# A change to a kernel

A Trainium2 kernel in raw Bass for eight cores. Each change is traced through the code before it is run; then its result is given, and at the end why.

## The inputs

The reference program's inputs, by name, type and shape, before any split over the cores:

~~~text
x: float32 [16, 256, 128]
ctx_1024: float32 [16, 64, 128]
mask_BxS2_bf0: bool [16, 64]
mask_BxS2_bk0: bool [16, 64]
g_xattn: float32 [2]
g_ffn: float32 [2]
L0_xattn_Wq: float32 [128, 128]
L0_xattn_bq: float32 [128]
L0_xattn_Wk: float32 [128, 128]
L0_xattn_bk: float32 [128]
L0_xattn_Wv: float32 [128, 128]
L0_xattn_bv: float32 [128]
L0_xattn_Wo: float32 [128, 128]
L0_xattn_bo: float32 [128]
L0_ffn_router_w: float32 [128, 4]
L0_ffn_router_b: float32 [4]
L0_ffn_w1: float32 [4, 128, 512]
L0_ffn_w3: float32 [4, 128, 512]
L0_ffn_w2: float32 [4, 512, 128]
L1_xattn_ln_x_w: float32 [128]
L1_xattn_ln_x_b: float32 [128]
L1_xattn_ln_l_w: float32 [128]
L1_xattn_ln_l_b: float32 [128]
L1_xattn_Wq: float32 [128, 512]
L1_xattn_Wkv: float32 [128, 1024]
L1_xattn_q_scale: float32 [64]
L1_xattn_k_scale: float32 [64]
L1_xattn_Wo: float32 [512, 128]
L1_xattn_ln_o_w: float32 [128]
L1_xattn_ln_o_b: float32 [128]
L1_ffn_Wg: float32 [8, 128]
L1_ffn_routing_bias: float32 [8]
L1_ffn_W1: float32 [8, 341, 128]
L1_ffn_W2: float32 [8, 341, 128]
L1_ffn_W3: float32 [8, 128, 341]
L1_ffn_Ws1: float32 [341, 128]
L1_ffn_Ws2: float32 [341, 128]
L1_ffn_Ws3: float32 [128, 341]
~~~

## The kernel

This version passes the check below. Parts that the changes do not touch are left out, as marked.

~~~python
from contextlib import ExitStack
import concourse.bass as bass
import numpy as np
from concourse import mybir
F32 = mybir.dt.float32
F32R = mybir.dt.float32r
I32 = mybir.dt.int32
U8 = mybir.dt.uint8
ACT = mybir.ActivationFunctionType
ALU = mybir.AluOpType
AX = mybir.AxisListType
P = 128
NCORES = 8
NB, NT, NCTX = 16 // NCORES, 256, 64
TOK, CTX = NB * NT, NB * NCTX
TILES = TOK // P
H0, C0 = 16, 8
H1, C1 = 8, 64
INNER = H1 * C1
KEYS = NT + NCTX
# ... lines 21 to 25 left out
LN_EPS = 1e-5
# ... lines 27 to 34 left out
class Layer:
    def __init__(self, name, experts, hidden, routed, top, g):
# ... lines 37 to 43 left out
        self.units = -(-self.hidden // P)
        self.width = [min(P, self.hidden - u * P) for u in range(self.units)]
        self.pattern, self.patterns = [], []
        for u in range(self.units):
            owners = [self.order[u * P + i][0] for i in range(self.width[u])]
            if self.shared and set(owners) == {0}:
                self.pattern.append(None)
                continue
# ... lines 52 to 55 left out
        self.gated = [u for u in range(self.units) if self.pattern[u] is not None]
    def gated_through(self, u):
        return sum(v <= u for v in self.gated)
    def spreads_at(self, u):
        return [p for p, v in enumerate(self.first_unit) if max(v, GATES_IN + 1) == u]
    @property
    def cols(self):
        return 2 * self.hidden + self.units * P
    def at(self, u):
        return u * 3 * P
    def unit_cols(self, u):
        return 2 * self.width[u] + P
# ... lines 68 to 76 stand in the diff
SEL_COLS = (len(L0.patterns) + len(L1.patterns)) * P
SEL_ROWS = P
WA_COLS = 3 * INNER
def pieces(cols, step):
    return [(at, min(step, cols - at)) for at in range(0, cols, step)]
def by_units(L, n):
    return [(L.at(u), sum(L.unit_cols(v) for v in range(u, min(u + n, L.units)))) for u in range(0, L.units, n)]
W0_UNITS, W1_UNITS = 2, 3
W0_PIECES, WA_PIECES, W1_PIECES = by_units(L0, W0_UNITS), pieces(WA_COLS, WA_COLS // 2), by_units(L1, W1_UNITS)
W0_EARLY, W0_NEXT, W1_IN_L0, W1_IN_START = 11, 4, 5, 5
def constants():
    inv = (1.0 / np.float32(10000.0) ** (np.arange(0, C0, 2, dtype=np.float32) / C0)).astype(np.float32)
    t = np.arange(NT, dtype=np.float32)[:, None] * inv[None, :]
# ... lines 90 to 93 left out
    scale = np.float32(C0 ** -0.5)
    rope = np.concatenate([cos[:, :NCTX], sin[:, :NCTX], cos[:, QPOS:] * scale, sin[:, QPOS:] * scale], 1)
    eye = np.eye(P, dtype=np.float32)
# ... lines 97 to 102 left out
    for L in (L0, L1):
# ... lines 104 to 153 left out
def build(nc, ins, out):
    ctx = ExitStack()
    ds = bass.ds
    with ctx:
        def sb(name, shape, dt=F32, scope=ctx):
            return scope.enter_context(nc.sbuf_tensor(name, shape, dt))
# ... lines 160 to 162 left out
        eye = sb("eye", [P, P])
# ... lines 164 to 170 left out
        stat, mv = sb("stat", [P, TILES, 6]), sb("mv", [P, TILES, 2])
        rs, nmr = sb("rs", [P, 3, TILES]), sb("nmr", [P, TILES])
# ... lines 173 to 175 left out
        g2 = sb("g2", [P, TILES, P], F32R)
# ... lines 177 to 185 left out
        act_t = sb("act_t", [P, 2, TOK], scope=scope_b)
# ... lines 187 to 192 left out
        gT = sb("gT", [P, TOK], F32R, scope=scope_b)
# ... lines 194 to 219 left out
        lat32 = sb("lat32", [P, TOK], scope=scope_c)
        kv_hi, kv_lo = (sb(n, [P, TOK], F32R, scope=scope_c) for n in ("kv_hi", "kv_lo"))
# ... lines 222 to 237 left out
        bank = [ctx.enter_context(nc.psum_tensor(f"bank{i}", [P, 512], F32)) for i in range(8)]
# ... lines 239 to 241 left out
        def col(name):
            k = FIRST["cols"][0] + COLS.index(name)
            return first[:, k:k + 1]
# ... lines 245 to 261 left out
        r_given, r_made = sem("variances_given"), sem("inverse_roots_made")
# ... lines 263 to 272 left out
        c_xn, c_xn1, c_lat, c_t, c_tl, c_hi, c_lo, c_proj, c_qk, c_sq, c_ss, c_v, c_rq, c_kcn, c_kn, c_turned, c_tq, c_tk = (
# ... lines 274 to 276 left out
        c_s, c_sm, c_nb, c_exp, c_rd, c_pn, c_pt, c_p0, c_p1, c_p2, c_pv, c_o, c_y, c_yd = (sem(n) for n in (
            "c_scores", "c_masked", "c_bias", "c_exp", "c_sum_reciprocals", "c_p_normed", "c_p_turned", "c_pT0",
            "c_pT1", "c_pT2", "c_pv", "c_oT", "c_y", "c_y_read"))
        class FfnSems:
            def __init__(self, L):
                self.rows, self.turned, self.x_hi, self.x_lo, self.logits, self.shifted, self.gate_exp, self.gates, \
                    self.gates_turned, self.gT, self.up, self.silu, self.h, self.gated, self.hi, self.lo, self.down, \
                    self.spread, self.y_read, self.y_turned, self.x = (sem(f"{L.name}_{n}") for n in (
                        "rows", "turned", "x_hi", "x_lo", "logits", "shifted", "gate_exp", "gates", "gates_turned",
# ... lines 286 to 305 stand in the diff
        QK_TILES = [w for w in WORK if w[0] == "p" and w[1] != "v"]
        V_TILES = [w for w in WORK if w[0] == "p" and w[1] == "v"]
        TQ, TK = [w for w in WORK if w[0] == "tq"], [w for w in WORK if w[0] in ("tc", "tk")]
        TURNS = [w for w in WORK if w[0] in ("tq", "tc", "tk")]
        PROJECTED = [w for w in WORK if w[0] == "p"]
        KEPT = [w for w in QK_TILES if w not in START[:2]]
        def read_of(w):
            if w[0] == "p":
                return (c_v, V_TILES.index(w) + 1) if w[1] == "v" else (c_sq, QK_TILES.index(w) + 1)
# ... lines 315 to 317 left out
        def bank_of(w):
            return bank[START_BANK[w] if w in START else 5 + REST.index(w) % 2]
        def sum_at(kind, t):
            return 1 + 4 * (t // 2) + 2 * (kind == "k") + t % 2
        SLOTS = NB * 4
        AHEAD = 2
        PT_BANKS = (2, 3, 7)
        N_BANKS, L_BANKS = (7, 3), (1, 3)
        SCORE_BANKS = {(m, t): {(0, 1): (2, 7), (1, 0): (4, 3)}.get((m, t), (0, 1)) for m in range(SLOTS) for t in range(2)}
        MIDDLE_BY_ACT = SLOTS - 2
# ... lines 328 to 331 left out
        def _(sp):
# ... lines 333 to 336 left out
            for n, (at, width) in enumerate(W0_PIECES):
# ... lines 338 to 346 left out
                sp.dma_start(w0_raw[:, at:at + width], ins["w0"][:, at:at + width]).then_inc(w0_loaded[n], 16)
            sp.dma_start(wo1[:, :, :], ins["wo1"]).then_inc(late_loaded, 16)
            for n, (at, width) in enumerate(WA_PIECES):
                sp.dma_start(wa_raw[:, at:at + width], ins["wa"][:, at:at + width]).then_inc(wa_loaded[n], 16)
            for n, (at, width) in enumerate(W1_PIECES):
                sp.dma_start(w1_raw[:, at:at + width], ins["w1"][:, at:at + width]).then_inc(w1_loaded[n], 16)
# ... lines 353 to 358 left out
        def _(pool):
# ... lines 360 to 362 left out
            def inverse_root(to, v, n, own_count, mul=1.0, add=LN_EPS, least=None):
                if least is None:
                    ins_ = pool.tensor_scalar(to, v, mul, add, ALU.mult, ALU.add)
                else:
                    ins_ = pool.tensor_scalar(to, v, least, None, ALU.max)
                ins_.then_inc(pool_own, 1)
                pool.wait_ge(pool_own, own_count)
                return pool.tensor_tensor(to, to, minus_half[:, 0:1].to_broadcast([P, n]), ALU.pow)
            def w1_lo_part(u):
                pool.wait_ge(w1_hi_made, u + 1)
                lo_part(w1_raw, w1_hi, w1_lo, L1.at(u), L1.unit_cols(u)).then_inc(w1_lo_made, 1)
# ... lines 374 to 386 left out
            def w0_lo_part(u):
                pool.wait_ge(w0_hi_made, u + 1)
                lo_part(w0_raw, w0_hi, w0_lo, L0.at(u), L0.unit_cols(u)).then_inc(w0_lo_made, 1)
# ... lines 390 to 394 left out
            pool.wait_ge(r_given, 1)
            inverse_root(rs[:, 1, 1:4], mv[:, 1:4, 1], 3, 2).then_inc(r_made, 1)
# ... lines 397 to 399 left out
            pool.tensor_tensor(barred[:, :], barred[:, :], C("barred"), ALU.add).then_inc(pool_own, 1)
# ... lines 401 to 403 left out
            pool.tensor_copy(eye_r[:, :], eye[:, :]).then_inc(a_eye_r, 1)
# ... lines 405 to 420 left out
            pool.wait_ge(r_given, 2)
            inverse_root(rs[:, 1, :], mv[:, :, 1], TILES, 7).then_inc(r_made, 1)
            pool.wait_ge(S_OF[L0.name].rows, 1)
            for u in range(W0_EARLY, W0_EARLY + W0_NEXT):
                w0_lo_part(u)
            pool.wait_ge(S_OF[L0.name].gates, 1)
            for u in range(W0_EARLY + W0_NEXT, L0.units):
# ... lines 428 to 430 left out
            for u in range(L0.units):
                h_low(L0, u)
                if u >= L0.units - W1_IN_L0:
                    w1_lo_part(u - L0.units + W1_IN_L0)
# ... lines 435 to 449 stand in the diff
                    pool.wait_ge(c_rq, 1)
                w1_lo_part(u)
            for m in range(SLOTS):
                for t in range(2):
                    p_normed(m, t)
                for u in rest[m * len(rest) // SLOTS:(m + 1) * len(rest) // SLOTS]:
                    w1_lo_part(u)
            pool.wait_ge(r_given, 5)
            inverse_root(rs[:, 1, 0:2], c_mv[:, :, 1], 2, 12).then_inc(r_made, 1)
            pool.wait_ge(r_given, 6)
            inverse_root(rs[:, 1, 2:4], mv[:, 2:4, 1], 2, 13).then_inc(r_made, 1)
            for u in range(L1.units):
                h_low(L1, u)
        @block.tensor
        def _(pe):
            def keep_clock_up(n, spare=wo1[:, :, :], to=0, parts=4):
                for _ in range(n):
                    pe.matmul(bank[to][:, 0:parts * P], eye[:, :], spare[:, 0:parts, :].rearrange("p a b -> p (a b)"),
                              start=True, stop=True)
            def pass_a():
# ... lines 470 to 502 left out
                pe.matmul(bank[5][0:1, 128:256], col("bv"), wA[:, 5, :], start=True, stop=True).then_inc(a_bv, 1)
# ... lines 504 to 506 left out
                pe.transpose(bank[6][:, 256:256 + CTX], ctxr[:, :], eye[:, :]).then_inc(c_ct, 1)
# ... lines 508 to 523 left out
                for k, done in ((0, a_pT0), (1, a_pT1)):
                    pe.wait_ge(done, 1)
# ... lines 526 to 541 left out
            def c_context(n):
                to, w0 = ((bank[C_BANKS[0]], INNER), (bank[C_BANKS[1]], 2 * INNER))[n]
                pe.wait_ge(*((S_OF[L0.name].silu, L0.units - 1), (S_OF[L0.name].h, L0.units - 2))[n])
                for q, (xt, wt) in enumerate(((ctx_hi, wa_hi), (ctx_hi, wa_lo), (ctx_lo, wa_hi))):
                    mm = pe.matmul(to[:, :], xt[:, :], wt[:, w0:w0 + INNER], start=(q == 0), stop=(q == 2))
                mm.then_inc(c_kvc, 1)
            def ffn(L, w_hi, w_lo, split_done):
                S, G = S_OF[L.name], L.gates
                def logits():
                    pe.wait_ge(S.x_lo, 1)
                    r0 = 0 if L is L0 else 2 * E0
                    for t in range(TILES):
                        o, part = t * 2 * L.E, slice(t * P, (t + 1) * P)
                        pe.matmul(bank[X_BANK][:, o:o + 2 * L.E], xs_hi[:, part], rw_r[:, r0:r0 + 2 * L.E],
                                  start=True, stop=False, skip_group_check=True)
                        mm = pe.matmul(bank[X_BANK][:, o:o + L.E], xs_lo[:, part], rw_r[:, r0:r0 + L.E],
                                       start=False, stop=True, skip_group_check=True)
# ... lines 559 to 570 stand in the diff
                    for n, ((to, at), q) in enumerate(steps):
                        if u == 0 and n == 4:
                            logits()
                        wt, xt = ((w_hi, xs_hi), (w_lo, xs_hi), (w_hi, xs_lo))[q]
                        mm = pe.matmul(to[0:w, :], wt[:, at:at + w], xt[:, :], start=(q == 0), stop=(q == 2))
                    mm.then_inc(S.up, 1)
# ... lines 577 to 582 stand in the diff
                        mm = pe.matmul(bank[Y_BANK][:, :], wt[0:w, at:at + P], ht[0:w, u % HS_BUFS, :],
                                       start=(u == 0 and q == 0), stop=(u == L.units - 1 and q == 2))
                    mm.then_inc(S.down, 1)
                if L is L0:
                    pe.wait_ge(a_rows, 1)
                pe.wait_ge(S.rows, 1)
                for t in range(TILES):
                    mm = pe.transpose(bank[X_BANK][:, t * P:(t + 1) * P], xn[:, t, :], eye[:, :])
                mm.then_inc(S.turned, 1)
                if L is L0:
                    pe.wait_ge(late_loaded, 16)
                keep_clock_up(1, wo1[:, :, :], A_BANKS[1], 2)
                pe.wait_ge(S.x_hi, 1)
                for u in range(L.units):
                    up(u)
# ... lines 598 to 604 stand in the diff
                            down(v)
                    for p in L.spreads_at(u):
                        pe.wait_ge(S.gT, 1)
                        if L is L0 and p == 0:
                            pe.wait_ge(sel_loaded, 16)
# ... lines 610 to 615 stand in the diff
                for v in range(L.units):
                    if L.down_slot(v) >= L.units:
                        if L is L0 and v >= L.units - 2:
                            c_context(v - L.units + 2)
                        down(v)
                for b in range(NB):
                    pe.wait_ge(S.y_read, b + 1)
                    for t in range(2):
                        a = b * NT + t * P
                        mm = pe.transpose(bank[Y_TURNED[b]][:, t * P:(t + 1) * P], acc[:, a:a + P], eye[:, :])
                    mm.then_inc(S.y_turned, 1)
            def c_work(w):
                to = bank_of(w)
                if w in REST:
                    n = REST.index(w)
                    pe.wait_ge(*(read_of(REST[n - 2]) if n >= 2 else ((c_tk, 3), (c_v, 1))[n]))
                else:
                    free = {("p", "k", 0): (S_OF[L0.name].x, NB), ("p", "v", 0): (c_tq, 1)}
                    if w in free:
                        pe.wait_ge(*free[w])
                if w[0] == "p":
                    _, kind, t = w
                    w0 = {"q": 0, "k": INNER, "v": 2 * INNER}[kind]
                    hi, lo = kv_hi[:, t * P:(t + 1) * P], kv_lo[:, t * P:(t + 1) * P]
                    if w[2] >= 2:
                        pe.wait_ge(c_lo, 2)
                    for q, (xt, wt) in enumerate(((hi, wa_hi), (hi, wa_lo), (lo, wa_hi))):
                        if q == 2 and w in START[:2]:
                            continue
                        mm = pe.matmul(to[:, :], xt, wt[:, w0:w0 + INNER], start=(q == 0), stop=(q == 2))
                    if w not in START[:2]:
                        mm.then_inc(c_proj, 1)
                    return
                _, b, c = w
                if w[0] == "o":
                    pe.wait_ge(c_o, 4 * b + 4)
                    for t in range(2):
                        for g in range(4):
                            mm = pe.matmul(to[:, t * P:(t + 1) * P], ocT[:, b, g, t * P:(t + 1) * P], wo1[:, g, :],
                                           start=(g == 0), stop=(g == 3))
                    mm.then_inc(c_y, 1)
                    return
                if w[0] == "tc":
                    pe.wait_ge(c_kcn, 1)
                    for k in range(4):
                        mm = pe.transpose(to[:, k * P:(k + 1) * P], kc32[:, k * P:(k + 1) * P], eye[:, :])
                else:
                    if w[0] == "tq":
                        pe.wait_ge(c_qk, KEPT.index(("p", "q", 2 * b + 1)) + 1)
                    else:
                        pe.wait_ge(c_kn, 3 if b else 1 + c // 2)
                    from_ = q32 if w[0] == "tq" else k32
                    for k in (0, 1):
                        for t in range(2):
                            mm = pe.transpose(to[:, k * NT + t * P:k * NT + (t + 1) * P],
                                              from_[:, 2 * b + t, (c + k) * P:(c + k + 1) * P], eye[:, :])
                mm.then_inc(c_turned, 1)
            def c_scores(m, t):
                b, g = divmod(m, 4)
                pe.wait_ge(c_tq, TQ.index(("tq", b, g // 2 * 2)) + 1)
                pe.wait_ge(c_tk, TK.index(("tk", b, g // 2 * 2)) + 1)
                if m < AHEAD:
                    if (m, t) == (1, 0):
                        pe.wait_ge(c_lat, 1)
                    if (m, t) == (1, 1):
                        pe.wait_ge(c_sm, 2)
                else:
                    pe.wait_ge(c_sm, 4 * m + 2 * t)
                for half in range(2):
                    part = slice(64 * half, 64 * half + 64)
                    pe.matmul(bank[SCORE_BANKS[m, t][half]][:, 0:KEYS], qcT[part, b, g, t * P:(t + 1) * P], kcT[part, b, g, :],
                              start=True, stop=True).then_inc(c_s, 1)
            def c_turn_p(m, kt):
# ... lines 689 to 695 left out
                at = kt * P if kt < 2 or b == 0 else KEYS - P
                r = P if kt < 2 or b == 1 else NCTX
                for it in range(4):
                    t, half = divmod(it, 2)
                    to = half * NT + t * P
                    mm = pe.transpose(bank[PT_BANKS[kt]][0:r, to:to + P], sc[:, m % 3, it, at:at + r], eye[:, :])
                mm.then_inc(c_pt, 1)
            def c_values(m):
# ... lines 704 to 706 left out
                pe.wait_ge(c_v, V_TILES.index(("p", "v", 2 * b + 1)) + 1)
# ... lines 708 to 718 left out
            def turn_rows(b):
# ... lines 720 to 722 left out
                for to, done in ((N_BANKS[b], c_t), (L_BANKS[b], c_tl)):
                    if done is c_t or to != N_BANKS[b]:
                        for t in range(2):
                            mm = pe.transpose(bank[to][:, t * P:(t + 1) * P], xn[:, 2 * b + t, :], eye[:, :])
                        mm.then_inc(done, 1)
            def pass_c():
                turn_rows(0)
                keep_clock_up(1, parts=2, to=2)
                pe.wait_ge(c_hi, 1)
                for w in START[:2]:
                    c_work(w)
                pe.wait_ge(c_lo, 1)
                for _, _, t in START[:2]:
# ... lines 736 to 738 left out
                for w in START[2:]:
                    c_work(w)
                c_scores(0, 0)
                c_scores(0, 1)
                for w in RAMP:
# ... lines 744 to 767 stand in the diff
            keep_clock_up(4, wA[:, 0:4, :])
            pe.wait_ge(rw_ready, 1)
            pe.wait_ge(c_clo, 1)
            ffn(L0, w0_hi, w0_lo, lambda u: pe.wait_ge(w0_lo_made, u + 1))
            keep_clock_up(4, to=1)
            pass_c()
            keep_clock_up(8)
            ffn(L1, w1_hi, w1_lo, lambda u: pe.wait_ge(w1_lo_made, u + 1))
        @block.scalar
        def _(act):
            def hi_part(raw, hi, at, width):
                return act.copy(hi[:, at:at + width], raw[:, at:at + width])
            def w0_hi_part(u):
                act.wait_ge(w0_loaded[u // W0_UNITS], 16)
                hi_part(w0_raw, w0_hi, L0.at(u), L0.unit_cols(u)).then_inc(w0_hi_made, 1)
            def w1_hi_part(u):
                act.wait_ge(w1_loaded[u // W1_UNITS], 16)
                hi_part(w1_raw, w1_hi, L1.at(u), L1.unit_cols(u)).then_inc(w1_hi_made, 1)
            def pass_a():
# ... lines 787 to 789 left out
                act.dma_start(eye[:, :], ins["eye"]).then_inc(eye_loaded, 16)
# ... lines 791 to 805 left out
                act.activation(omT[:, :], bank[0][:, 0:NB], ACT.Identity, scale=1.0 / NCTX).then_inc(a_mean, 1)
                act.wait_ge(c_ct, 1)
                act.activation(ctx32[:, :], bank[6][:, 256:256 + CTX], ACT.Identity, scale=col("ln_x_w"),
                               bias=col("ln_x_b")).then_inc(c_c32, 1)
                act.wait_ge(a_mean, 2)
                act.copy(om_rows[:, :, :], omT[:, :].unsqueeze(2).to_broadcast([P, NB, P])).then_inc(a_om, 1)
                act.wait_ge(c_c32, 1)
                act.copy(ctx_hi[:, :], ctx32[:, :]).then_inc(c_chi, 1)
                for g in range(4):
                    part = slice(4 * g, 4 * g + 4)
                    act.wait_ge(a_sm, g + 1)
                    act.activation(pr[:, part, :], sm[:, part, :], ACT.Exp).then_inc(a_exp, 1)
# ... lines 818 to 820 left out
                act.copy(pT[:, 0:4, :].rearrange("p a b -> p (a b)"), bank[5][:, :]).then_inc(a_pT0, 1)
                act.copy(oT[:, :, 0:P - NCTX], omT[:, :].unsqueeze(2).to_broadcast([P, NB, P - NCTX])).then_inc(a_ou, 1)
                for u in range(hi_early + 3, L0.units):
                    w0_hi_part(u)
                act.wait_ge(a_nmr, 1)
                for t in (0, 2):
                    ins_ = act.activation(xn[:, t, :], x[:, t, :], ACT.Identity, scale=rs[:, 1, t:t + 1],
                                          bias=nmr[:, t:t + 1])
                ins_.then_inc(a_rows, 1)
            def ffn(L):
                S, E, G = S_OF[L.name], L.E, L.gates
                def silu(u):
                    w = L.width[u]
# ... lines 834 to 840 stand in the diff
                    if L.pattern[u] is not None:
                        act.wait_ge(S.gated, L.gated_through(u))
                    if u >= HS_BUFS:
                        act.wait_ge(S.down, u - HS_BUFS + 1)
                    act.copy(h_hi[0:w, u % HS_BUFS, :], h32[0:w, u % H_BUFS, :]).then_inc(S.hi, 1)
                act.wait_ge(S.turned, 1)
                act.copy(xs_hi[:, :], bank[X_BANK][:, :]).then_inc(S.x_hi, 1)
                if L is L0:
                    for n, piece in enumerate(WA_PIECES):
                        act.wait_ge(wa_loaded[n], 16)
                        hi_part(wa_raw, wa_hi, *piece).then_inc(wa_hi_made, 1)
                act.wait_ge(S.shifted, 1)
                act.activation(gex[:, :, 0:E], lgd[:, :, 0:E], ACT.Exp).then_inc(S.gate_exp, 1)
                for u in range(L.units):
# ... lines 855 to 861 stand in the diff
                    if L is L0:
                        for v in (2 * u - 2, 2 * u - 1):
                            if 0 <= v < L1.units:
                                w1_hi_part(v)
                for v in range(L.units):
                    if L.high_slot(v) >= L.units:
                        h_high(v)
                if L is L0:
                    act.wait_ge(c_kvc, 1)
                    act.activation(sq[:, 1, :], bank[C_BANKS[0]][:, :], ACT.Square).then_inc(c_ctx_read, 1)
                    act.copy(kc32[:, :], bank[C_BANKS[0]][:, :]).then_inc(c_ctx_read, 1)
                    act.activation(warm[:, :], tg[:, 0:1], ACT.Exp)
                act.wait_ge(S.down, L.units)
                for b in range(NB):
                    part = slice(b * NT, (b + 1) * NT)
                    act.copy(acc[:, part], bank[Y_BANK][:, part]).then_inc(S.y_read, 1)
            def c_context_in():
                act.wait_ge(c_kvc, 2)
                act.copy(vc32[:, :], bank[C_BANKS[1]][:, :]).then_inc(c_ctx_read, 1)
# ... lines 881 to 889 stand in the diff
                if n >= 1:
                    act.wait_ge(c_ss, n)
                act.activation(sq[:, n % 2, :], bank_of(w)[:, :], ACT.Square).then_inc(c_sq, 1)
            def c_work(w):
                from_ = bank_of(w)
                if w[0] == "p":
                    _, kind, t = w
                    act.wait_ge(c_proj, PROJECTED.index(w) + 1)
                    if kind == "v":
                        act.copy(v32[:, t, :], from_[:, :]).then_inc(c_v, 1)
                        return
                    act.copy((q32 if kind == "q" else k32)[:, t, :], from_[:, :]).then_inc(c_qk, 1)
                    if w in REST:
                        c_square(w)
                    return
                if w[0] == "o":
                    return
                _, b, c = w
                act.wait_ge(c_turned, TURNS.index(w) + 1)
                if w[0] == "tq":
                    act.copy(qcT[:, b, c:c + 2, :].rearrange("p a b -> p (a b)"), from_[:, :]).then_inc(c_tq, 1)
                elif w[0] == "tc":
                    for k in range(NB):
                        ins_ = act.activation(kcT[:, k, :, NT:KEYS],
                                              from_[:, :].rearrange("p (c j) -> p c j", c=4)[:, :, k * NCTX:(k + 1) * NCTX],
                                              ACT.Copy, scale=qks[:, 0:1])
                    ins_.then_inc(c_tk, 1)
                else:
                    act.activation(kcT[:, b, c:c + 2, 0:NT], from_[:, :].rearrange("p (c j) -> p c j", c=2), ACT.Copy,
                                   scale=qks[:, 0:1]).then_inc(c_tk, 1)
            def c_exps(m, t):
                b, g = divmod(m, 4)
                small = smalls[m % 3]
                act.wait_ge(c_nb, 2 * m + t + 1)
                for it in (2 * t, 2 * t + 1):
                    s_ = sc[:, m % 3, it, :]
                    at = (1 + 4 * b + t) * H1 + 2 * g + it % 2
                    ins_ = act.activation(s_, s_, ACT.Exp, scale=rqb[:, 1, at:at + 1], bias=small[:, 1, it:it + 1],
                                          accum_out=small[:, 2, it:it + 1])
                ins_.then_inc(c_exp, 1)
            def c_p_in(m):
                b = m // 4
                if m >= 2:
                    act.wait_ge(c_pv, m - 1)
                act.wait_ge(c_pt, 3 * m + 1)
                act.copy(pcT[:, m % 2, 0, :], bank[PT_BANKS[0]][:, :]).then_inc(c_p0, 1)
                if m >= MIDDLE_BY_ACT:
                    act.wait_ge(c_pt, 3 * m + 2)
                    act.copy(pcT[:, m % 2, 1, :], bank[PT_BANKS[1]][:, :]).then_inc(c_p1, 1)
                act.wait_ge(c_pt, 3 * m + 3)
                part = slice(NCTX * b, NCTX * (b + 1))
                act.copy(pcT[part, m % 2, 2, :], bank[PT_BANKS[2]][part, :]).then_inc(c_p2, 1)
            def c_o_in(m):
                b, g = divmod(m, 4)
                act.wait_ge(c_pv, m + 1)
                act.copy(ocT[:, b, g, :], bank[4][:, 0:NT]).then_inc(c_o, 1)
            def pass_c():
                c_context_in()
                c_inputs(0)
                act.wait_ge(c_xn, 2)
                for t in (2, 3):
                    ins_ = act.activation(xn[:, t, :], x[:, t, :], ACT.Identity, scale=rs[:, 1, t:t + 1],
                                          bias=nmr[:, t:t + 1])
# ... lines 953 to 962 stand in the diff
                for w in RAMP:
                    c_work(w)
                c_exps(0, 1)
                c_exps(1, 0)
                c_exps(1, 1)
                for m in range(SLOTS):
                    first, second, third = beside(m)
# ... lines 970 to 987 stand in the diff
            ffn(L1)
        @block.vector
        def _(dve):
            done = [0]
            def link(ins_):
                done[0] += 1
                ins_.then_inc(own, 1)
                dve.wait_ge(own, done[0])
            def rsqrt(v, n, mul=1.0, add=LN_EPS, least=None, buf=rs, at=0):
                if least is None:
                    link(dve.tensor_scalar(buf[:, 0, at:at + n], v, mul, add, ALU.mult, ALU.add))
                else:
                    link(dve.tensor_scalar(buf[:, 0, at:at + n], v, least, None, ALU.max))
                a, y, s = (buf[:, k, at:at + n] for k in range(3))
                link(dve.tensor_scalar(y.bitcast(I32), a.bitcast(I32), -0.5, float(MAGIC), ALU.mult, ALU.add))
# ... lines 1003 to 1013 left out
            def row_stats(tiles, given=False):
# ... lines 1015 to 1019 left out
                if given:
                    ins_.then_inc(r_given, 1)
                else:
                    link(ins_)
            def root_made(n, at, count):
                dve.wait_ge(r_made, count)
# ... lines 1026 to 1036 left out
            def pass_a():
                dve.memset(g2[:, :, :].bitcast(F32), 0.0).then_inc(a_zero, 1)
# ... lines 1039 to 1046 left out
                ins_.then_inc(r_given, 1)
# ... lines 1048 to 1068 left out
                dve.tensor_tensor(qT[:, :, :], qr1[:, :, :], qr2[:, :, :], ALU.add).then_inc(a_q, 1)
# ... lines 1070 to 1076 left out
                dve.tensor_tensor(line[:, 2 * P:3 * P], bank[5][0:1, 128:256], line[:, 0:P], ALU.add).then_inc(a_line, 1)
# ... lines 1078 to 1084 left out
                for g in range(4):
                    part = slice(4 * g, 4 * g + 4)
# ... lines 1087 to 1112 left out
                ins_.then_inc(S_OF[L0.name].rows, 1)
            def ffn(L):
                S, E, G, sh = S_OF[L.name], L.E, L.gates, L.shared
                hot = ghot[:, :, sh:sh + E]
                def route():
# ... lines 1118 to 1120 left out
                    bias, tri = ("router_b", "tri0") if L is L0 else ("routing_bias", "tri1")
# ... lines 1122 to 1124 left out
                    dve.tensor_tensor(d, l, gred[:, 0, :].unsqueeze(2).to_broadcast([P, TILES, E]), ALU.subtract)\
                       .then_inc(S.shifted, 1)
# ... lines 1127 to 1133 left out
                    link(dve.tensor_tensor(gt, gt, eq, ALU.add))
                    link(dve.tensor_reduce(hot, gt, AX.X, ALU.add))
# ... lines 1136 to 1138 left out
                    link(dve.tensor_reduce(gred[:, 1, :], hot, AX.X, ALU.add))
# ... lines 1140 to 1142 left out
                        dve.tensor_copy(ghot[:, :, 0:1], tg[:, L.g:L.g + 1].unsqueeze(1).to_broadcast([P, TILES, 1]))
                    link(dve.tensor_tensor(hot, hot, gred[:, 2, :].unsqueeze(2).to_broadcast([P, TILES, E]), ALU.mult))
                    link(dve.tensor_copy(g2[:, :, 0:G], ghot[:, :, 0:G]))
                    dve.tensor_tensor(g2[:, :, G:2 * G], ghot[:, :, 0:G], g2[:, :, 0:G].bitcast(F32), ALU.subtract)\
# ... lines 1147 to 1153 stand in the diff
                    h = h32[0:w, u % H_BUFS, :]
                    if L.pattern[u] is None:
                        ins_ = dve.scalar_tensor_tensor(out=h, in0=a, scalar=tg[0:w, L.g:L.g + 1], in1=b,
                                                        op0=ALU.mult, op1=ALU.mult)
# ... lines 1158 to 1160 left out
                def gate(u):
# ... lines 1162 to 1167 left out
                    dve.tensor_tensor(h, h, bank[G_BANKS[p % 2]][0:w, :], ALU.mult).then_inc(S.gated, 1)
# ... lines 1169 to 1179 left out
                if L is L0:
# ... lines 1181 to 1183 left out
            def residual(L, b):
# ... lines 1185 to 1187 left out
                y = bank[Y_TURNED[b]][:, 0:NT].rearrange("p (t d) -> p t d", t=2)
                dve.tensor_tensor(xs, y, xs, ALU.add).then_inc(S.x, 1)
            def c_setup_all():
                for b in range(NB):
                    dve.memset(key_row[:, b, 0:NT], 0.0)
                    dve.tensor_scalar(key_row[:, b, NT:KEYS], kmask[:, b, :], 1.0, -NEG / 2, ALU.subtract, ALU.mult)
                for k, name in enumerate(("ln_o_w", "ln_o_b")):
                    dve.tensor_scalar(lno[:, k, :], row(name), tg[:, 1:2], None, ALU.mult)
# ... lines 1196 to 1208 stand in the diff
                dve.tensor_reduce(ss[:, n, :], source.rearrange("p (h c) -> p h c", h=H1), AX.X, ALU.add)\
                   .then_inc(c_ss, 1)
            def c_work(w):
                if w[0] == "p" and w[1] != "v":
                    n = QK_TILES.index(w)
                    dve.wait_ge(c_sq, n + 1)
                    c_sum(sum_at(w[1], w[2]), sq[:, n % 2, :])
            def scaled(to, keys, n, h0=0, h1=H1):
                inv = rqb[:, 1, n * H1 + h0:n * H1 + h1].unsqueeze(2).to_broadcast([P, h1 - h0, C1])
                part = slice(h0 * C1, h1 * C1)
                of_heads = lambda a: a[:, part].rearrange("p (h c) -> p h c", c=C1)
                return dve.tensor_tensor(of_heads(to), of_heads(keys), inv, ALU.mult)
            def c_norms(b):
                n0, n1 = (1, 5) if b == 0 else (5, 9)
                dve.wait_ge(c_ss, n1)
                rsqrt(ss[:, n0:n1, :].rearrange("p j h -> p (j h)"), (n1 - n0) * H1, least=1e-24, buf=rqb, at=n0 * H1)
# ... lines 1225 to 1236 left out
            def c_masked(m, t):
                b, g = divmod(m, 4)
                small = smalls[m % 3]
                if m >= 3:
                    dve.wait_ge(c_pt, 3 * (m - 2))
                for half in range(2):
                    it = 2 * t + half
                    dve.wait_ge(c_s, 4 * m + it + 1)
                    dve.tensor_tensor_reduce(sc[:, m % 3, it, :], bank[SCORE_BANKS[m, t][half]][:, 0:KEYS], key_row[:, b, :], 1.0, NEG,
                                             ALU.add, ALU.max, small[:, 0, it:it + 1]).then_inc(c_sm, 1)
                dve.wait_ge(c_sm, 4 * m + 2 * t + 2)
                r = rqb[:, 1, :].rearrange("p (j h) -> p j h", h=H1)[:, 1 + 4 * b + t, 2 * g:2 * g + 2]
                dve.scalar_tensor_tensor(out=small[:, 1, 2 * t:2 * t + 2], in0=small[:, 0, 2 * t:2 * t + 2],
                                         scalar=-1.0, in1=r, op0=ALU.mult, op1=ALU.mult).then_inc(c_nb, 1)
            def c_reciprocals(m, t):
                small = smalls[m % 3]
                part = slice(2 * t, 2 * t + 2)
                dve.wait_ge(c_exp, 2 * m + t + 1)
                dve.reciprocal(small[:, 3, part], small[:, 2, part]).then_inc(c_rd, 1)
            def c_p_in(m):
                if m >= 2:
                    dve.wait_ge(c_pv, m - 1)
                dve.wait_ge(c_pt, 3 * m + 2)
                dve.tensor_copy(pcT[:, m % 2, 1, :], bank[PT_BANKS[1]][:, :]).then_inc(c_p1, 1)
            def c_y_stats(b):
# ... lines 1262 to 1272 left out
                else:
                    ins_.then_inc(r_given, 1)
                    dve.wait_ge(r_given, 5)
# ... lines 1276 to 1280 left out
            def c_add(b):
                r = rsqrt(c_mv[:, :, 1], 2) if b == 0 else root_made(2, 0, 5)
                dve.wait_ge(c_yd, b + 1)
                for t in range(2):
                    ins_ = dve.scalar_tensor_tensor(out=tile(2 * b + t), in0=yn[:, t, :], scalar=r[:, t:t + 1],
                                                    in1=tile(2 * b + t), op0=ALU.mult, op1=ALU.add)
                link(ins_)
                row_stats((2 * b, 2 * b + 1), given=b == 1)
            def pass_c():
                for b in range(NB):
                    residual(L0, b)
                    dve.wait_ge(S_OF[L0.name].x, b + 1)
# ... lines 1293 to 1295 left out
                dve.scalar_tensor_tensor(out=nmr[:, 2:4], in0=mv[:, 2:4, 0], scalar=-1.0, in1=r,
                                         op0=ALU.mult, op1=ALU.mult).then_inc(c_xn, 1)
                c_low(0)
                for w in START[:4]:
# ... lines 1300 to 1332 stand in the diff
                    if m == SLOTS - 2:
                        c_add(0)
                rows_in(slice(0, 2))
                c_y_stats(1)
                c_add(1)
            pass_a()
            ffn(L0)
# ... lines 1340 to 1357 left out
~~~

## The check

Each version is built for the chip and then run in the instruction-level simulator with its race detector on. The run must end, and the outputs must be finite and agree with the reference within bounds. A version can fail by a data race, a semaphore race, a deadlock, NaN or inf, wrong values, a read of memory that it has not written, or a refusal by the build. The simulator fills memory that was never written with NaN and refuses most reads of bytes that still belong to an earlier tile.

## Change 1, to the kernel above

~~~diff
--- before.py
+++ after.py
@@ -68,9 +68,9 @@
     def high_slot(self, u):
         return u + 1 if u < self.gated[0] else max(u + 1, GATES_IN + 2)
     def down_slot(self, u):
-        return u + 3 if u < self.gated[0] else max(u + 3, GATES_IN + 3 + (u - self.gated[0] + 1) // 2)
+        return u + 4 if u < self.gated[0] else max(u + 3, GATES_IN + 3 + (u - self.gated[0] + 1) // 2)
 H_BUFS, HS_BUFS = 6, 4
-GATES_IN = 2
+GATES_IN = 3
 L0 = Layer("f0", E0, F0, E0, K0, 2)
 L1 = Layer("f1", E1 + 1, F1, E1, K1, 3)
 SEL_AT = {L0.name: 0, L1.name: len(L0.patterns) * P}
@@ -286,20 +286,23 @@
                         "gT", "up", "silu", "h", "gated", "hi", "lo", "down", "spread", "y_read",
                         "y_turned", "x"))
         S_OF = {L0.name: FfnSems(L0), L1.name: FfnSems(L1)}
-        A_BANKS, B_BANKS, Y_BANK, X_BANK = (0, 1), (2, 3, 6), 4, 7
+        A_BANKS, B_BANKS, Y_BANK, X_BANK = (1, 0), (3, 2, 6), 4, 7
         G_BANKS = (5, X_BANK)
+        def a_bank(u):
+            return bank[A_BANKS[u] if u < 2 else Y_BANK if u == 2 else A_BANKS[(u + 1) % 2]]
+        def b_bank(u):
+            return bank[B_BANKS[u] if u < 3 else X_BANK if u == 3 else B_BANKS[(u - 1) % 3]]
         Y_TURNED = (X_BANK, 5)
-        C_BANKS = (A_BANKS[L0.units % 2], B_BANKS[(L0.units - 3) % 3])
+        C_BANKS = (A_BANKS[(L0.units + 1) % 2], B_BANKS[(L0.units - 1) % 3])
         START = [("p", "k", 0), ("p", "k", 1), ("p", "q", 0), ("p", "q", 1), ("tq", 0, 0), ("tc", 0, 0), ("tq", 0, 2),
                  ("p", "v", 0), ("tk", 0, 0), ("tk", 0, 2)]
         START_BANK = dict(zip(START, (5, 2, 6, 4, 6, 1, 4, 6, 0, 5)))
         RAMP = [("p", "v", 1)]
         BESIDE_SLOT = {0: ([], [("p", "k", 2), ("p", "k", 3)], []),
                        1: ([], [("p", "q", 2), ("p", "q", 3)], [("tq", 1, 0), ("tq", 1, 2)]),
-                       2: ([], [], [("tk", 1, 0)]),
-                       3: ([], [("tk", 1, 2), ("p", "v", 2), ("p", "v", 3)], []),
+                       2: ([], [("p", "v", 2), ("p", "v", 3)], [("tk", 1, 0), ("tk", 1, 2)]),
                        4: ([], [("o", 0, 0)], [])}
-        LATE_SCORES = (2, 3)
+        EARLY = [("p", "k", 2)]
         END = [("o", 1, 0)]
         REST = RAMP + [w for both in BESIDE_SLOT.values() for part in both for w in part] + END
         WORK = START + REST
@@ -435,15 +438,15 @@
             rest = list(range(W1_IN_L0 + W1_IN_START, L1.units))
             pool.wait_ge(c_ss, 1)
             inverse_root(rqb[:, 1, 0:H1], ss[:, 0, :], H1, 8, least=1e-24).then_inc(pool_own, 1)
+            for b in range(NB):
+                pool.wait_ge(r_given, 3 + b)
+                inverse_root(rs[:, 1, 2 * b:2 * b + 2], mv[:, 2 * b:2 * b + 2, 1], 2, 10 + b, 1.0 + LN_EPS,
+                             LN_EPS * LN_EPS).then_inc(r_made, 1)
             pool.wait_ge(c_ctx_read, 2)
             pool.wait_ge(pool_own, 9)
             keys = kc32[:, :].rearrange("p (h c) -> p h c", h=H1)
             pool.tensor_tensor(keys, keys, rqb[:, 1, 0:H1].unsqueeze(2).to_broadcast([P, H1, C1]), ALU.mult)\
                 .then_inc(c_kcn, 1)
-            for b in range(NB):
-                pool.wait_ge(r_given, 3 + b)
-                inverse_root(rs[:, 1, 2 * b:2 * b + 2], mv[:, 2 * b:2 * b + 2, 1], 2, 10 + b, 1.0 + LN_EPS,
-                             LN_EPS * LN_EPS).then_inc(r_made, 1)
             pool.wait_ge(c_lo, 1)
             for u in range(W1_IN_L0, W1_IN_L0 + W1_IN_START):
                 if u == W1_IN_L0 + 3:
@@ -559,12 +562,14 @@
                     mm.then_inc(S.logits, 1)
                 def up(u):
                     w = L.width[u]
-                    if u >= len(A_BANKS):
-                        pe.wait_ge(S.silu, u - len(A_BANKS) + 1)
-                    if u >= len(B_BANKS):
-                        pe.wait_ge(S.h, u - len(B_BANKS) + 1)
+                    if u >= 3:
+                        pe.wait_ge(S.silu, u - 2 if u < 5 else u - 1)
+                    if u == 3:
+                        pe.wait_ge(S.shifted, 1)
+                    if u >= 4:
+                        pe.wait_ge(S.h, u - 3 if u < 7 else u - 2)
                     split_done(u)
-                    a, b = (bank[A_BANKS[u % 2]], L.at(u)), (bank[B_BANKS[u % 3]], L.at(u) + w)
+                    a, b = (a_bank(u), L.at(u)), (b_bank(u), L.at(u) + w)
                     steps = [(to, q) for to in (a, b) for q in range(3)]
                     if u == 0:
                         steps.sort(key=lambda step: step[1] == 2)
@@ -577,6 +582,8 @@
                 def down(u):
                     w, at = L.width[u], L.at(u) + 2 * L.width[u]
                     pe.wait_ge(S.hi, u + 1)
+                    if u == 0:
+                        pe.wait_ge(S.silu, 3)
                     for q, (wt, ht) in enumerate(((w_hi, h_hi), (w_lo, h_hi), (w_hi, h_lo))):
                         if q == 2:
                             pe.wait_ge(S.lo, u + 1)
@@ -598,7 +605,7 @@
                     if u == GATES_IN:
                         pe.wait_ge(S.gates, 1)
                         for t in range(TILES):
-                            mm = pe.transpose(bank[X_BANK][:, t * P:(t + 1) * P], g2[:, t, :].bitcast(F32), eye[:, :])
+                            mm = pe.transpose(bank[G_BANKS[0]][:, t * P:(t + 1) * P], g2[:, t, :].bitcast(F32), eye[:, :])
                         mm.then_inc(S.gates_turned, 1)
                     for v in range(L.units):
                         if L.down_slot(v) == u:
@@ -610,6 +617,8 @@
                         if p >= len(G_BANKS):
                             last = max(v for v in L.gated if L.pattern[v] == p - len(G_BANKS))
                             pe.wait_ge(S.gated, L.gated_through(last))
+                        if p == 1:
+                            pe.wait_ge(S.h, 4)
                         at = SEL_AT[L.name] + p * P
                         pe.matmul(bank[G_BANKS[p % 2]][:, :], sel[:, at:at + P], gT[:, :], start=True,
                                   stop=True).then_inc(S.spread, 1)
@@ -744,24 +753,33 @@
                     c_work(w)
                 c_scores(1, 0)
                 c_scores(1, 1)
+                for w in EARLY:
+                    c_work(w)
+                pe.wait_ge(c_v, 2)
+                keep_clock_up(2, to=5)
                 for m in range(SLOTS):
                     first, second, third = beside(m)
                     for w in first:
                         c_work(w)
-                    if m + AHEAD < SLOTS and m not in LATE_SCORES:
+                    if m + AHEAD < SLOTS and m not in (2, 3):
                         c_scores(m + AHEAD, 0)
                     for kt in range(3):
                         c_turn_p(m, kt)
                     for w in second:
-                        c_work(w)
-                    if m + AHEAD < SLOTS and m not in LATE_SCORES:
+                        if w not in EARLY:
+                            c_work(w)
+                    if m == 3:
+                        c_scores(4, 1)
+                    elif m + AHEAD < SLOTS and m != 2:
                         c_scores(m + AHEAD, 1)
                     c_values(m)
                     for w in third:
                         c_work(w)
-                    if m in LATE_SCORES:
-                        c_scores(m + AHEAD, 0)
-                        c_scores(m + AHEAD, 1)
+                    if m == 2:
+                        c_scores(4, 0)
+                    if m == 3:
+                        c_scores(5, 0)
+                        c_scores(5, 1)
                 for w in END:
                     c_work(w)
             pass_a()
@@ -834,7 +852,7 @@
                     act.wait_ge(S.up, u + 1)
                     if u >= 2:
                         act.wait_ge(S.h, u - 1)
-                    act.activation(act_t[0:w, u % 2, :], bank[A_BANKS[u % 2]][0:w, :], ACT.Silu).then_inc(S.silu, 1)
+                    act.activation(act_t[0:w, u % 2, :], a_bank(u)[0:w, :], ACT.Silu).then_inc(S.silu, 1)
                 def h_high(u):
                     w = L.width[u]
                     act.wait_ge(S.h, u + 1)
@@ -855,7 +873,7 @@
                     silu(u)
                     if u == GATES_IN:
                         act.wait_ge(S.gates_turned, 1)
-                        act.copy(gT[:, :], bank[X_BANK][:, :]).then_inc(S.gT, 1)
+                        act.copy(gT[:, :], bank[G_BANKS[0]][:, :]).then_inc(S.gT, 1)
                     for v in range(L.units):
                         if L.high_slot(v) == u:
                             h_high(v)
@@ -881,9 +899,8 @@
             def c_inputs(b):
                 part = slice(b * NT, (b + 1) * NT)
                 act.wait_ge(c_t, b + 1)
-                for to, done in ((kv_hi, c_hi), (lat32, c_lat))[0:b + 1]:
-                    act.activation(to[:, part], bank[N_BANKS[b]][:, 0:NT], ACT.Identity, scale=col("ln_l_w"),
-                                   bias=col("ln_l_b")).then_inc(done, 1)
+                act.activation(kv_hi[:, part], bank[N_BANKS[b]][:, 0:NT], ACT.Identity, scale=col("ln_l_w"),
+                               bias=col("ln_l_b")).then_inc(c_hi, 1)
             def c_square(w):
                 n = QK_TILES.index(w)
                 act.wait_ge(c_proj, PROJECTED.index(w) + 1)
@@ -953,10 +970,12 @@
                 ins_.then_inc(c_xn1, 1)
                 for w in START[:4]:
                     c_square(w)
-                for w in START[2:7]:
+                for w in START[2:4]:
+                    c_work(w)
+                c_inputs(1)
+                for w in START[4:7]:
                     c_work(w)
                 c_work(("tk", 0, 0))
-                c_inputs(1)
                 c_work(("tk", 0, 2))
                 c_work(("p", "v", 0))
                 c_exps(0, 0)
@@ -970,18 +989,21 @@
                     for w in first:
                         c_work(w)
                     c_p_in(m)
-                    if m + AHEAD < SLOTS and m not in LATE_SCORES:
+                    if m == 3:
+                        c_exps(4, 0)
+                        c_exps(4, 1)
+                    elif m + AHEAD < SLOTS and m != 2:
                         c_exps(m + AHEAD, 0)
                     for w in second:
                         c_work(w)
-                    if m + AHEAD < SLOTS and m not in LATE_SCORES:
+                    if m + AHEAD < SLOTS and m not in (2, 3):
                         c_exps(m + AHEAD, 1)
                     c_o_in(m)
                     for w in third:
                         c_work(w)
-                    if m in LATE_SCORES:
-                        c_exps(m + AHEAD, 0)
-                        c_exps(m + AHEAD, 1)
+                    if m == 3:
+                        c_exps(5, 0)
+                        c_exps(5, 1)
             pass_a()
             ffn(L0)
             pass_c()
@@ -1147,7 +1169,7 @@
                        .then_inc(S.gates, 1)
                 def hidden(u):
                     w = L.width[u]
-                    a, b = act_t[0:w, u % 2, :], bank[B_BANKS[u % 3]][0:w, :]
+                    a, b = act_t[0:w, u % 2, :], b_bank(u)[0:w, :]
                     dve.wait_ge(S.silu, u + 1)
                     if u >= H_BUFS:
                         dve.wait_ge(S.lo, u - H_BUFS + 1)
@@ -1196,13 +1218,15 @@
                 link(dve.tensor_scalar(qks[:, :], col("q_scale"), col("k_scale"), float(C1 ** 0.5), ALU.mult, ALU.mult))
             def c_low(b):
                 part = slice(b * NT, (b + 1) * NT)
+                dve.wait_ge(c_tl, b + 1)
+                dve.wait_ge(c_hi, b + 1)
+                lat = dve.tensor_scalar(lat32[:, part], bank[L_BANKS[b]][:, 0:NT], col("ln_l_w"), col("ln_l_b"),
+                                        ALU.mult, ALU.add)
                 if b == 0:
-                    dve.wait_ge(c_tl, 1)
-                    link(dve.tensor_scalar(lat32[:, part], bank[L_BANKS[b]][:, 0:NT], col("ln_l_w"), col("ln_l_b"),
-                                           ALU.mult, ALU.add))
+                    link(lat)
                 else:
+                    lat.then_inc(c_lat, 1)
                     dve.wait_ge(c_lat, 1)
-                dve.wait_ge(c_hi, b + 1)
                 dve.tensor_tensor(kv_lo[:, part], lat32[:, part], kv_hi[:, part].bitcast(F32), ALU.subtract)\
                    .then_inc(c_lo, 1)
             def c_sum(n, source):
@@ -1300,33 +1324,42 @@
                     c_work(w)
                 c_norms(0)
                 scaled_keys(0)
+                c_low(1)
                 c_masked(0, 0)
                 c_masked(0, 1)
                 c_reciprocals(0, 0)
                 c_masked(1, 0)
                 c_reciprocals(0, 1)
-                c_low(1)
                 c_masked(1, 1)
                 c_reciprocals(1, 0)
                 c_reciprocals(1, 1)
                 for m in range(SLOTS):
                     first, second, third = beside(m)
-                    if m in LATE_SCORES:
+                    if m == 3:
                         c_p_in(m)
+                        c_masked(4, 1)
+                        c_reciprocals(4, 0)
+                        c_reciprocals(4, 1)
+                        for t in range(2):
+                            c_masked(5, t)
+                        for t in range(2):
+                            c_reciprocals(5, t)
+                        continue
                     if m + AHEAD < SLOTS:
                         c_masked(m + AHEAD, 0)
-                    if m < MIDDLE_BY_ACT and m not in LATE_SCORES:
+                    if m < MIDDLE_BY_ACT and m != 2:
                         c_p_in(m)
-                    if m + AHEAD < SLOTS:
+                    if m + AHEAD < SLOTS and m != 2:
                         c_masked(m + AHEAD, 1)
                         c_reciprocals(m + AHEAD, 0)
                     for w in first + second + third:
                         c_work(w)
                     if m == 1:
                         c_norms(1)
-                    if m + AHEAD < SLOTS:
+                    if m + AHEAD < SLOTS and m != 2:
                         c_reciprocals(m + AHEAD, 1)
                     if m == 1:
+                        c_p_in(2)
                         scaled_keys(1)
                     if m == SLOTS - 3:
                         c_y_stats(0)
~~~

### Trace

**Step 1. The hunks in order.**
- `down_slot`, `GATES_IN` 2 to 3: when gates turn, spreads, high parts and downs are issued.
- Banks: `A_BANKS` (1, 0), `B_BANKS` (3, 2, 6). `a_bank` puts unit 2 in bank 4, `b_bank` puts unit 3 in bank 7. `C_BANKS` has new indices; tk and v tiles of `REST` are reordered; `EARLY` is new.
- Pool: the two `r_given` 3 and 4 roots move ahead of `wait_ge(c_ctx_read, 2)`.
- PE `up`: waits on `silu`, `shifted`, `h`. `down(0)`: waits `silu` 3. Gates turn into bank 5. Spread 1 waits `h` 4.
- PE `pass_c`: early k2, two clock matmuls in bank 5, scores 4 and 5 split differently.
- ACT: `silu` and `gT` use new banks; `c_inputs` no longer writes `lat32`; `c_inputs(1)` moves earlier; exps are reordered.
- DVE: `hidden` reads `b_bank`; `c_low` makes `lat32` for both b and waits `c_tl`, b+1; `c_low(1)` moves ahead of `c_masked(0, 0)`; the slot loop is reordered.

**Step 2. Gate banks and up waits.** `a_bank`: u=0,1,2,3,4,5 gives 1,0,4,1,0,1. Does each reuse wait for its reader? up(3) waits `silu` 1 (unit 0), up(4) waits 2 (unit 1), up(5) waits 4 (unit 3). All match.

`b_bank`: u=0..7 gives 3,2,6,7,3,2,6,3. up(4), up(5), up(6) wait `h` 1, 2, 3; up(7) waits 5, which covers unit 4. That matches too. Bank 4 passes from unit 2 to the down sums after `pe.wait_ge(S.silu, 3)`.

Bank 7 at u=3 overwrites the logits once `S.shifted` is 1. The route's readers of the bank are partly left out, so whether one follows `shifted` is not shown. The printed later operands are named `gt`, `eq`, `hot`, `gred`, `ghot`, `tg`, `g2`, and the exp takes `lgd`.

**Step 3. Gates turned into bank 5.** At u=3, PE writes bank 5 and ACT copies it with `S.gT`. Spread 0 writes bank 5 at u=4 or later, after `pe.wait_ge(S.gT, 1)`. Spread 1 writes bank 7 after `h` 4, so unit 3's `hidden` has read it. hidden(3) needs only silu(3), hence up(3), which is issued earlier. The place of `gate` in the DVE loop is left out.

**Step 4. Can the later slots lock in L0?** No shared expert, so gated[0] is 0. High slots for u=0..4 are all 5; down slots for u=0..5 are 6,7,7,8,8,9. At slot 5 ACT reaches h_high(4), which waits `down` 1. PE issues down(0) at slot 6 after up(6), which needs `silu` 5 and `h` 3; both come from ACT work before that stop. Middle trip: h_high(6) at slot 7 waits `down` 3, and down(2) is at slot 7 after up(7), which waits `silu` 6 and `h` 5. It advances on the printed lines.

**Step 5. C_BANKS.** `A_BANKS[(units+1) % 2]` is the bank of unit units-2; the wait `silu` units-1 covers it. `B_BANKS[(units-1) % 3]` is the bank of unit units-3; the wait `h` units-2 covers it. The unit count is left out, so the meeting with `keep_clock_up(1, parts=2, to=2)` cannot be settled for every count.

**Step 6. The new c_tl wait.** The old `c_low` waited `c_tl` only for b=0:
`if b == 0: dve.wait_ge(c_tl, 1)`; for b=1 it waited `c_lat`, which ACT's `c_inputs(1)` raised.
The new one runs `dve.wait_ge(c_tl, b + 1)` always, so c_low(1) needs 2. Who raises `c_tl`, and how often?

The printed raiser is `turn_rows`:
`for to, done in ((N_BANKS[b], c_t), (L_BANKS[b], c_tl)):`
`if done is c_t or to != N_BANKS[b]:` ... `mm.then_inc(done, 1)`
with the untouched line `N_BANKS, L_BANKS = (7, 3), (1, 3)`.

Trip b=0: pair (7, c_t) is taken, `c_t` = 1. Pair (1, c_tl): 1 != 7, taken, `c_tl` = 1.
Trip b=1: pair (3, c_t) is taken, `c_t` = 2. Pair (3, c_tl): `done is c_t` is false, and 3 != 3 is false, so the body is skipped. `c_tl` stays 1.

The increment stands after the t loop inside the `if`, so each taken pair adds exactly 1. The total over the kernel is 1, and the wait asks for 2. Lines 720 to 722 and 736 to 738 are left out; the former precede this loop and the latter begin inside the loop over `START[:2]`. No printed line elsewhere raises `c_tl`, and no hunk touches the bank tuples or the condition.

**Step 7. Who stops with DVE.** DVE halts at the head of c_low(1), after `scaled_keys(0)` and before `c_masked(0, 0)`.
- `lat.then_inc(c_lat, 1)` never issues, so `c_lat` stays 0, and PE stops in c_scores(1, 0) at `pe.wait_ge(c_lat, 1)`, if it gets that far.
- `c_lo` stays at 1, so the early k2, which waits `c_lo` 2, could not start either.
- `c_nb` stays 0, so ACT stops in c_exps(0, 0) at `c_nb` 1.
- Pool's `p_normed` is left out, but the softmax sums it would need are never made.

Could ACT release DVE? ACT raises `c_hi` to 2 from bank 3, but that is the wait after `c_tl`. Nothing ACT does raises `c_tl`. The Trainium skill's page on debugging hangs names an unsatisfiable semaphore wait as a usual cause of a kernel-level hang; this is one.

**Step 8. Remaining places, briefly.** Had the wait been met, DVE and ACT would both read bank 3, ordered by `dve.wait_ge(c_hi, b + 1)`. The new DVE `tensor_scalar` has one PSUM tensor input and two [P, 1] scalars, already the form used for b=0. In `REST`, v2 is index 7 (bank 6), v3 index 8 (bank 5), tk10 index 9 (bank 6), tk12 index 10 (bank 5); each waits on the reader two places earlier. Pool's moved roots keep their own counts 10 and 11, while `pool_own` 9 is waited afterwards and is a lower bound that later increments do not spoil.

**Step 9. Weighing.** The unsatisfied `c_tl` wait holds on every schedule: one increment exists for a wait of 2. The doubts of steps 2 and 5 rest on unseen lines and are only possible. The forecast is that layer 0 completes, `pass_c` begins, and the run stops with DVE in c_low(1), PE at `c_lat` and ACT at `c_nb`.

Verdict before the run: it deadlocks (chance of passing: 3 in 100).

### Result

The version deadlocked.

~~~text
DeadlockException: Deadlock detected!
simulate(): machine quiescent with 37 timeline(s) still parked — deadlock:
  core 0 I-1861: parked on SemWait { wait: SyncWait { sync_type: semaphore, id: 201, ant_name: Some("c_bias"), wait_mode: sem_ge_imm, wait_value: Some(1), wait_reg: None }, receive_overhead_ns: 8 }
  core 0 I-233: parked on SemWait { wait: SyncWait { sync_type: semaphore, id: 203, ant_name: Some("c_sum_reciprocals"), wait_mode: sem_ge_imm, wait_value: Some(1), wait_reg: None }, receive_overhead_ns: 35 }
[cut]
~~~

## Trying a fix

Step 6 found it: `c_tl` reaches 1 and c_low(1) asks for 2, so `c_masked(0, 0)` never runs and "c_bias" stays below 1, as I-1861 reports. The message is cut. Bank 3's second turn is counted by `c_t`, so b=1 must wait `c_t` 2.

~~~diff
--- before.py
+++ after.py
@@ -1219,5 +1219,5 @@
             def c_low(b):
                 part = slice(b * NT, (b + 1) * NT)
-                dve.wait_ge(c_tl, b + 1)
+                dve.wait_ge(*((c_tl, 1), (c_t, 2))[b])
                 dve.wait_ge(c_hi, b + 1)
                 lat = dve.tensor_scalar(lat32[:, part], bank[L_BANKS[b]][:, 0:NT], col("ln_l_w"), col("ln_l_b"),
~~~

`turn_rows(1)` raises `c_t` to 2 after both transposes into bank 3, so DVE can proceed; `c_hi` 2 still orders its read after that of ACT. `c_lat` then frees bank 3 for c_scores(1, 0). The remaining risk is a fault in the reordered slots that the deadlock hid. The printed counts for scores 4 and 5, `c_sm` 16, 18 and 20, can all be met, which keeps that risk moderate. Chance of passing: 86 in 100.

The patched version passed the check.

The run confirms that waiting for `c_t` 2 removes the deadlock and that the reordered slots finish in the simulator; the patched version was not run on a chip. The patch cures the fault and gives up no part of the change. The cause's "must wait `c_t` 2" is too strong: ACT's `act.wait_ge(c_t, b + 1)` precedes `c_hi` 2, which DVE awaits anyway. Keeping only the b=0 wait on `c_tl` would also do. The call of `turn_rows(1)` is likely in left-out lines. The try's list of counts for scores 4 and 5 lacks one: `c_scores(5, 1)` waits for `c_sm` 22, which `c_masked(5, 0)` supplies.

## Why change 1 failed

The deciding rule, that a count of 1 never meets a wait for at least 2, comes from the code.

Before the change, DVE asked for `c_tl` only at b=0. At b=1 ACT made `lat32` itself from bank 3 after its own wait on `c_t`, and DVE waited for `c_lat`.

A chip would hang too (not run): no instruction supplies the count, and the Trainium skill's page on debugging hangs lists unsatisfiable semaphore waits as a cause.

The trace in hindsight. Step 6 decided it by running both trips of `turn_rows`. Step 7's prediction for ACT agrees with the printed message; its PE stop at `c_lat` is not in the printed part.

One reason in step 4 is false: it says that `silu` 5 and `h` 3 both come from ACT work, but the hidden rows are made by DVE's `hidden`. Its conclusion stands, since ACT's `silu(5)` waits by `act.wait_ge(S.h, u - 1)` for `h` 4 before that stop.

The doubts of steps 2 and 5 rested on left-out route lines and the unit count. The patched version keeps those lines, so the check found no fault there. Step 4 took `gated[0]` as 0 for L0, though the lines computing `shared` and the patterns are left out, and it did not trace L1's new `u + 4` branch; the pass covers both in the simulator only.

To carry over. When a wait that was guarded by `if b == 0` is made to run for every b, count the producer's increments trip by trip, including any condition that skips the increment because two purposes share a bank.
